# A change to a kernel

A Trainium2 kernel in raw Bass. Each change is traced through the code before it is run; then its result is given, and at the end why.

## The inputs

From the reference program:

~~~python
kernel_name = 'mk_metaformer_d2_conv_nchw512_r4_cc1b7e'
~~~

The reference program's inputs, by name, type and shape:

~~~text
x: float32 [2, 128, 64, 64]
L0_conv_w1: float32 [128, 1, 64, 1]
L0_conv_w2: float32 [128, 1, 1, 64]
L0_conv_g1: float32 [128]
L0_conv_b1: float32 [128]
L0_conv_g2: float32 [128]
L0_conv_b2: float32 [128]
L0_conv_lw1: float32 [256, 128]
L0_conv_lb1: float32 [256]
L0_conv_lw2: float32 [128, 256]
L0_conv_lb2: float32 [128]
L0_ffn_Wr: float32 [8, 128]
L0_ffn_br: float32 [8]
L0_ffn_W1: float32 [8, 128, 512]
L0_ffn_b1: float32 [8, 512]
L0_ffn_W2: float32 [8, 512, 128]
L0_ffn_b2: float32 [8, 128]
L1_conv_w1: float32 [8, 128]
L1_conv_b1: float32 [8]
L1_conv_w2: float32 [128, 8]
L1_conv_b2: float32 [128]
L1_ffn_gate_w: float32 [128, 8]
L1_ffn_gate_b: float32 [8]
L1_ffn_w1: float32 [8, 128, 512]
L1_ffn_b1: float32 [8, 512]
L1_ffn_w2: float32 [8, 512, 128]
L1_ffn_b2: float32 [8, 128]
~~~

## The kernel

This version passes the check below. Parts that the changes do not touch are left out, as marked.

~~~python
from contextlib import ExitStack, contextmanager
import numpy as np
import concourse.bass as bass
from concourse import mybir
ALU = mybir.AluOpType
ACT = mybir.ActivationFunctionType
AX = mybir.AxisListType
F32 = mybir.dt.float32
BF16 = mybir.dt.bfloat16
I32 = mybir.dt.int32
U32 = mybir.dt.uint32
P = 128
IMAGES, SIDE = 2, 64
TOKENS = SIDE * SIDE
BLOCKS = TOKENS // P
GROUP = 4
GROUPS = BLOCKS // GROUP
EXPERTS, CHOICES, HIDDEN = 8, 2, 512
CHUNKS = HIDDEN // P
PAIRS = CHOICES * TOKENS
SLOTS = 256
HALVES = SLOTS // P
TILES = (PAIRS - EXPERTS) // SLOTS + EXPERTS
EMPTY = 2 * PAIRS
RING = 4
KERNELS = 7
UNITS = 4
BIAS = CHUNKS + 1
# ... lines 29 to 34 stand in the diff
    def value(self, back=0):
        n = self.n - back
        return n if self.x is None else self.x + n
    def step(self, ins=None):
        self.n += 1
        if ins is not None:
            ins.then_inc(self.sem, 1)
    def wait(self, back=0):
        self.eng.wait_ge(self.sem, self.value(back))
@contextmanager
def rounds(eng, times, *counts):
    first = [c.n for c, _ in counts]
    with eng.Fori(0, times) as i:
        for c, per in counts:
            c.x = i * per
        yield i
    for (c, per), n in zip(counts, first):
        assert c.n - n == per, (c.sem, c.n - n, per)
# ... lines 53 to 63 stand in the diff
        n = (self.s + d) * per + (per if part is None else part)
        return n if self.i is None else self.i * (RING * per) + n
    def slot(self, n, d=0):
        return (self.s + d) % n
# ... lines 68 to 81 stand in the diff
          L1_ffn_b2, out):
    with ExitStack() as ctx:
# ... lines 84 to 87 left out
        def sem(name):
            return ctx.enter_context(nc.semaphore(name))
        xn_rows = [nc.dram_tensor(f"xn_rows{u}", [TOKENS, P], F32).ap() for u in range(UNITS)]
        y_rows = [nc.dram_tensor(f"y_rows{u}", [PAIRS, P], F32).ap() for u in range(UNITS)]
        state = [sb(f"state{b}", [P, TOKENS]) for b in range(IMAGES)]
        tok = [sb(f"tok{b}", [P, BLOCKS, P]) for b in range(IMAGES)]
        work = [sb(f"work{i}", [P, TOKENS]) for i in range(3)]
        work_tok = [w[:].rearrange("p (t c) -> p t c", t=BLOCKS) for w in work]
        ident = sb("ident", [P, P])
        ones = sb("ones", [P, P], BF16)
        before = sb("before", [P, P], BF16)
# ... lines 99 to 114 left out
        lw2T = sb("lw2T", [P, 2, P])
# ... lines 116 to 120 left out
        routerT = sb("routerT", [P, 2, EXPERTS])
# ... lines 122 to 126 left out
        mix_w1T = sb("mix_w1T", [P, EXPERTS])
        mix_w2 = sb("mix_w2", [P, EXPERTS])
        mix_w2T = sb("mix_w2T", [EXPERTS, P])
# ... lines 130 to 145 left out
        za = sb("za", [P, BLOCKS, EXPERTS])
        zb = sb("zb", [P, BLOCKS, EXPERTS])
        prob = sb("prob", [P, BLOCKS, EXPERTS])
# ... lines 149 to 165 left out
        tile_expert = [sb(f"tile_expert{i}", [P, TILES], I32) for i in range(2)]
        tile_rows = [sb(f"tile_rows{i}", [P, TILES, 2, HALVES]) for i in range(2)]
        tile_bias = [sb(f"tile_bias{i}", [P, TILES, BIAS]) for i in range(2)]
        gap = sb("gap", [P, 1])
        mix_h = sb("mix_h", [EXPERTS, 1])
        mix_s = sb("mix_s", [P, 4])
        mix_hot = sb("mix_hot", [P, 3, KERNELS])
        g_slot = sb("g_slot", [P, RING, HALVES], U32)
        s_slot = sb("s_slot", [P, RING, HALVES], U32)
        b_slot = sb("b_slot", [P, 2, BIAS])
        xg = sb("xg", [P, RING, HALVES, P])
        xT = sb("xT", [P, 2, SLOTS])
        w1s = sb("w1s", [P, RING, HIDDEN])
        w2s = sb("w2s", [P, RING, CHUNKS, P])
        hT = sb("hT", [P, 2, CHUNKS, SLOTS])
        yT = sb("yT", [P, 2, SLOTS])
        yr = sb("yr", [P, RING, HALVES, P])
# ... lines 183 to 186 left out
        turn_ps = ps("turn_ps", [P, 2, 512])
        acc_ps = ps("acc_ps", [P, 512])
        s_par = sem("params_loaded")
# ... lines 190 to 198 stand in the diff
        s_ln = sem("normalised_group_for_tensor")
        s_state = sem("state_for_tensor")
        s_exp_in = sem("exp_input_ready")
        s_exp = sem("exp_done")
        s_xn = sem("normalised_rows_ready")
        s_xn_st = [sem(f"normalised_rows_stored{u}") for u in range(UNITS)]
        s_table = sem("tile_tables_ready")
# ... lines 206 to 208 left out
        s_gath = [sem(f"gathered{i}") for i in range(RING)]
        s_w = [sem(f"weights_loaded{i}") for i in range(RING)]
# ... lines 211 to 218 left out
        s_scat = [sem(f"scattered{i}") for i in range(RING)]
        s_begun = sem("indirect_dmas_begun")
        s_buf = sem("work_buffers_free")
        s_y_in = [sem(f"expert_rows_loaded{u}") for u in range(UNITS)]
        s_out = sem("image_out_ready")
        s_done = sem("output_stored")
# ... lines 225 to 252 left out
        CONSTS = 14
        block = ctx.enter_context(nc.Block())
# ... lines 255 to 264 stand in the diff
                sp.dma_start(w2s[:, s, :, :], W2[layer][bass.ds(e, 1)].rearrange("a (p c) d -> (a p) c d", c=CHUNKS)) \
                    .then_inc(s_w[s], 16)
            def store_normalised(u):
# ... lines 268 to 281 stand in the diff
                    sp.wait_ge(s_scat[last.slot(RING, -d)], last.landed(-d, HALVES))
                sp.wait_ge(s_buf, u + 1)
# ... lines 284 to 289 stand in the diff
                    sp.dma_start(state[b][:, q * h:(q + 1) * h],
                                 x[b].rearrange("c h w -> c (h w)")[:, q * h:(q + 1) * h]).then_inc(s_x[b][q], 16)
# ... lines 292 to 307 stand in the diff
            big = dict(allow_small_or_imprecise_dtypes=True)
            pool.memset(ident[:], 0.0).then_inc(s_const, 1)
# ... lines 310 to 313 left out
            pool.affine_select(out=ident[:], in_=ident[:], compare_op=ALU.not_equal, fill=1.0, base=0,
                               pattern=[[-1, P]], channel_multiplier=1).then_inc(s_const, 1)
            pool.affine_select(out=before[:], in_=ones[:], compare_op=ALU.is_ge, fill=0.0, base=-1,
                               pattern=[[1, P]], channel_multiplier=-1).then_inc(s_const, 1)
            pool.affine_select(out=spread[:], in_=spread[:], compare_op=ALU.not_equal, fill=1.0, base=0,
                               pattern=[[P, IMAGES], [-1, IMAGES], [1, P]], channel_multiplier=-2).then_inc(s_const, 1)
            pool.memset(resets[:, :, 0:1], 0.0).then_inc(s_const, 1)
            pool.iota(lane[:], [[1, P]], base=0, channel_multiplier=0, **big).then_inc(s_const, 1)
            pool.iota(block_no[:], [[1, TILES * HALVES]], base=0, channel_multiplier=0, **big).then_inc(s_const, 1)
            pool.iota(tile_no[:], [[1, TILES]], base=0, channel_multiplier=0, **big).then_inc(s_const, 1)
            pool.iota(row_hi[:], [[TOKENS, CHOICES]], base=0, channel_multiplier=BLOCKS, **big).then_inc(s_const, 1)
            pool.iota(row_lo[:], [[1, BLOCKS]], base=1, channel_multiplier=0, **big).then_inc(s_const, 1)
            pool.iota(rank_no[:], [[-1, EXPERTS]], base=EXPERTS, channel_multiplier=0, **big).then_inc(s_const, 1)
            pool.iota(expert_no[:], [[1, EXPERTS]], base=0, channel_multiplier=0, **big).then_inc(s_const, 1)
            pool.iota(step_no[:], [[1, KERNELS]], base=0, channel_multiplier=0, **big).then_inc(s_const, 1)
            def gather(t, d):
                s = t.slot(RING, d)
# ... lines 331 to 337 stand in the diff
                s = t.slot(RING, d)
# ... lines 339 to 362 stand in the diff
                if t.old(d - 2):
                    act.wait_ge(s_h_ps, t.done(d - 2, 2))
# ... lines 365 to 376 stand in the diff
                    ins = act.activation(hT[:, s, c, :], h_ps[c // 2][:, c % 2, :], func, bias=b_slot[:, s, c:c + 1])
                    if c % 2:
                        ins.then_inc(s_h_sb, 1)
            def copy_y(t, d):
                s = t.slot(2, d)
                act.wait_ge(s_y_ps, t.done(d))
                if t.old(d - 2):
                    act.wait_ge(s_yr_ps, t.done(d - 2))
                act.activation(yT[:, s, :], yT_ps[:, 0:SLOTS], ACT.Identity, bias=b_slot[:, s, CHUNKS:BIAS]) \
# ... lines 386 to 411 stand in the diff
                    if t.has(0):
                        activate(t)
                    if t.has(-1):
# ... lines 415 to 440 stand in the diff
                for k in range(GROUP):
                    t = group * GROUP + k
                    mm = pe.transpose(bank[:, k * P:(k + 1) * P], source(t), ident[:])
                mm.then_inc(s_turned, 1)
            def channel(b):
                return lambda t: state[b][:, t * P:(t + 1) * P]
            def router_products(b, layer, group):
                for k in range(GROUP):
                    t = group * GROUP + k
# ... lines 450 to 456 stand in the diff
                for g in range(GROUPS):
# ... lines 458 to 468 stand in the diff
                    pe.wait_ge(s_hot, u * CHOICES + k + 1)
                    for t in range(BLOCKS):
                        mm = pe.matmul(acc_ps[:, 0:2 * n], hot_lane[:, t, :], hot_block[:, t, :, :]
                                       .rearrange("p a q -> p (a q)"), start=(k == 0 and t == 0),
                                       stop=(k == CHOICES - 1 and t == BLOCKS - 1))
                    mm.then_inc(s_hot_used, 1)
            ready = [0]
            def wait_ready():
                ready[0] += 1
                pe.wait_ge(s_ready, ready[0])
            def turn_x(t, d):
                pe.wait_ge(s_gath[t.slot(RING, d)], t.landed(d, HALVES))
                if t.old(d - 1):
                    pe.wait_ge(s_xt_sb, t.done(d - 1))
                for h in range(HALVES):
                    mm = pe.transpose(xT_ps[:, h * P:(h + 1) * P], xg[:, t.slot(RING, d), h, :], ident[:])
                mm.then_inc(s_xt_ps, 1)
            def up(t):
                pe.wait_ge(s_xt_sb, t.done())
                pe.wait_ge(s_w[t.slot(RING)], t.landed(0, 2))
                for c in range(CHUNKS):
                    if c % 2 == 0 and t.old(-1):
                        pe.wait_ge(s_h_sb, t.done(-1, 2, c // 2 + 1))
# ... lines 492 to 495 left out
            def down(t, d):
                s = t.slot(2, d)
                if t.old(d - 1):
                    pe.wait_ge(s_y_sb, t.done(d - 1))
                for c in range(CHUNKS):
                    if c % 2 == 0:
                        pe.wait_ge(s_h_sb, t.done(d, 2, c // 2 + 1))
                    mm = pe.matmul(yT_ps[:, 0:SLOTS], w2s[:, t.slot(RING, d), c, :], hT[:, s, c, :],
                                   start=(c == 0), stop=(c == CHUNKS - 1))
                mm.then_inc(s_y_ps, 1)
            def turn_y(t, d):
                s = t.slot(2, d)
                pe.wait_ge(s_y_sb, t.done(d))
                if t.old(d - 1):
                    pe.wait_ge(s_yr_sb, t.done(d - 1))
# ... lines 511 to 518 stand in the diff
                    if t.has(0):
                        up(t)
                    if t.has(-1):
# ... lines 522 to 528 stand in the diff
            for j in range(2):
                pe.transpose(bank[:, j * P:(j + 1) * P], lw1[:, j, :], ident[:])
                mm = pe.transpose(bank[:, (2 + j) * P:(3 + j) * P], lw2[:, j, :], ident[:])
            mm.then_inc(s_turned, 1)
            bank = use()
# ... lines 534 to 537 left out
            pe.transpose(bank[:, 3 * P + EXPERTS:3 * P + 2 * EXPERTS], bias2[1][:], ident[0:EXPERTS, 0:EXPERTS]) \
                .then_inc(s_turned, 1)
            wait_ready()
            bank = use()
            for layer in range(2):
                mm = pe.transpose(bank[:, layer * EXPERTS:(layer + 1) * EXPERTS], router[:, layer, :],
                                  ident[0:EXPERTS, 0:EXPERTS])
            mm.then_inc(s_turned, 1)
            ln = [0]
            def turn_back(source, groups=range(GROUPS)):
                for g in groups:
                    ln[0] += 1
                    pe.wait_ge(s_ln, ln[0])
                    turn_blocks(source, g)
            for b in range(IMAGES):
                for g in range(GROUPS):
                    if g % (GROUPS // 2) == 0:
                        pe.wait_ge(s_x[b][g // (GROUPS // 2)], 16)
# ... lines 556 to 563 left out
            mm.then_inc(s_turned, 1)
            wait_ready()
            bank = use()
            for j in range(2):
                mm = pe.matmul(bank[:, j * IMAGES:(j + 1) * IMAGES], lw1T[:, j, :], gates[:, 0, :], start=True, stop=True)
            mm.then_inc(s_turned, 1)
            wait_ready()
            bank = use()
            for j in range(2):
                mm = pe.matmul(bank[:, 0:IMAGES], lw2T[:, j, :], hid[:, j, :], start=(j == 0), stop=(j == 1))
            mm.then_inc(s_turned, 1)
            wait_ready()
            bank = use()
            pe.transpose(bank[0:IMAGES, 0:P], gates[:, 1, :], ident[:]).then_inc(s_turned, 1)
# ... lines 578 to 602 stand in the diff
            turned = Count(s_turned, dve)
            def op(ins):
                own.step(ins)
                own.wait()
            def read(n=None):
                bank = turned.n % 2
                turned.step()
                turned.wait()
                return turn_ps[:, bank, :]
# ... lines 612 to 624 left out
                op(dve.scalar_tensor_tensor(v, v, 1.0 / (2 * n), tmp, ALU.mult, ALU.add))
                op(dve.tensor_scalar(v, v, eps, None, ALU.add))
# ... lines 627 to 649 stand in the diff
                        at = i * GROUP + g
                        ins = dve.tensor_scalar(dst[:, bass.ds(at, 1), :].rearrange("p a c -> p (a c)"),
                                                src[:, bass.ds(at, 1), :].rearrange("p a c -> p (a c)"),
                                                mean[:, bass.ds(at, 1)], rstd[:, bass.ds(at, 1)],
                                                ALU.subtract, ALU.mult)
                    if signal:
                        ins.then_inc(s_ln, 1)
                    else:
                        own.step(ins)
                if not signal:
# ... lines 660 to 672 stand in the diff
            dve.tensor_copy(mix_w2T[:], bank[0:EXPERTS, 2 * P:3 * P])
            for layer in range(2):
                at = 3 * P + layer * EXPERTS
# ... lines 676 to 688 stand in the diff
                normalise(tok[b], tok[b], True)
                to_channels(work[b])
                img = work[b][:].rearrange("p (h w) -> p h w", h=SIDE)
                mul = work[2][:].rearrange("p (h w) -> p h w", h=SIDE)
# ... lines 693 to 706 left out
                op(dve.tensor_scalar(line, line, 0.0, None, ALU.max))
            op(dve.tensor_tensor(lines[:, 0, :, :], lines[:, 0, :, :], lines[:, 1, :, :], ALU.mult))
# ... lines 709 to 725 stand in the diff
            dve.tensor_scalar(soft_s[:, 1:2], soft_s[:, 0:1], -1.0, None, ALU.mult).then_inc(s_exp_in, 1)
            dve.wait_ge(s_exp, 1)
# ... lines 728 to 738 stand in the diff
                op(dve.tensor_reduce(top[:, 1, :], src[:], AX.X, ALU.max))
                op(dve.tensor_tensor(zb[:], src[:], bc(top[:, 1, :].unsqueeze(2), [P, BLOCKS, EXPERTS]), ALU.is_ge))
# ... lines 741 to 744 left out
            def route(u):
                layer, b = divmod(u, IMAGES)
                hot = u % 2
                to_tokens(b)
                token_stats(1e-5)
                if u:
                    dve.wait_ge(s_xn_st[u - 1], 16)
                normalise(tok[b], work_tok[0], False)
                dve.sem_inc(s_xn, 1)
# ... lines 754 to 756 left out
                dve.sem_inc(s_acc_free, 1)
                op(dve.tensor_tensor(z[:], z[:], bc(router_b[:, layer, :].unsqueeze(1), [P, BLOCKS, EXPERTS]), ALU.add))
                op(dve.tensor_reduce(top[:, 0, :], z[:], AX.X, ALU.max))
                dve.tensor_tensor(za[:], z[:], bc(top[:, 0, :].unsqueeze(2), [P, BLOCKS, EXPERTS]), ALU.subtract) \
                    .then_inc(s_exp_in, 1)
                one_hot_top(z, 0)
                first = chosen[:, 0, :, :].rearrange("p e t -> p t e")
                op(dve.scalar_tensor_tensor(z[:], first, -3.0e38, z[:], ALU.mult, ALU.add))
                one_hot_top(z, 1)
                dve.tensor_tensor(chosen_any[:], chosen[:, 0, :, :], chosen[:, 1, :, :], ALU.add).then_inc(s_ready, 1)
                dve.wait_ge(s_exp, u + 2)
                op(dve.tensor_reduce(top[:, 2, :], prob[:], AX.X, ALU.add))
                op(dve.reciprocal(top[:, 2, :], top[:, 2, :]))
                op(dve.tensor_tensor(prob[:], prob[:], bc(top[:, 2, :].unsqueeze(2), [P, BLOCKS, EXPERTS]), ALU.mult))
                for k in range(CHOICES):
                    op(dve.tensor_tensor(za[:], prob[:], chosen[:, k, :, :].rearrange("p e t -> p t e"), ALU.mult))
                    op(dve.tensor_reduce(share[b][:, k, :], za[:], AX.X, ALU.add))
                if layer == 0:
                    op(dve.tensor_tensor(top[:, 3, :], share[b][:, 0, :], share[b][:, 1, :], ALU.add))
                    op(dve.reciprocal(top[:, 3, :], top[:, 3, :]))
                    op(dve.tensor_tensor(share[b][:], share[b][:], bc(top[:, 3, :].unsqueeze(1), [P, CHOICES, BLOCKS]),
# ... lines 778 to 787 stand in the diff
                op(dve.tensor_scalar(n_tiles_i[:], counts, float(SLOTS - 1), None, ALU.add))
# ... lines 789 to 830 left out
                dve.sem_inc(s_acc_free, 1)
# ... lines 832 to 839 left out
                dve.sem_inc(s_table, 1)
            def combine(u):
                b = u % IMAGES
                dve.sem_inc(s_buf, 1)
                dve.wait_ge(s_y_in[u], 16 * CHOICES)
                for k in range(CHOICES):
                    last = k == CHOICES - 1 and u >= IMAGES
                    with rounds(dve, GROUPS, (own, 0 if last else 1)) as i:
                        for g in range(GROUP):
                            at = i * GROUP + g
                            one = tok[b][:, bass.ds(at, 1), :].rearrange("p a c -> p (a c)")
                            ins = dve.scalar_tensor_tensor(
                                one, work_tok[1 + k][:, bass.ds(at, 1), :].rearrange("p a c -> p (a c)"),
                                share[b][:, k, bass.ds(at, 1)], one, ALU.mult, ALU.add)
                        if last:
                            ins.then_inc(s_ln, 1)
                        else:
                            own.step(ins)
                    if not last:
                        own.wait()
            def mix(b):
                with rounds(dve, GROUPS, (own, 1)) as i:
                    for g in range(GROUP):
                        at = i * GROUP + g
                        ins = dve.bn_stats(stats[:, bass.ds(at, 1), :].rearrange("p a s -> p (a s)"),
                                     tok[b][:, bass.ds(at, 1), :].rearrange("p a c -> p (a c)"))
# ... lines 866 to 872 stand in the diff
                    ap = tok[b][:, bass.ds(i * GROUP, GROUP), :]
                    dve.tensor_tensor(ap, ap, work_tok[0][:, bass.ds(i * GROUP, GROUP), :], ALU.add).then_inc(s_ln, 1)
                to_channels(state[b])
                op(dve.tensor_reduce(gap[:], work[1][:], AX.X, ALU.add))
# ... lines 877 to 887 stand in the diff
                op(dve.tensor_scalar(mix_s[:, 3:4], mix_s[:, 1:2], 1.0, mix_s[:, 0:1], ALU.add, ALU.subtract))
# ... lines 889 to 892 left out
                op(dve.scalar_tensor_tensor(state[b][:], work[1][:], mix_hot[:, 0, 0:1], state[b][:], ALU.mult, ALU.add))
                pool_in = work[1][:].rearrange("p (h w) -> p h w", h=SIDE)
                across = work[2][:].rearrange("p (h w) -> p h w", h=SIDE)
                last, edge = SIDE - 1, SIDE - 2
                def grow(k):
                    dve.tensor_tensor(across[:, :, 1:last], pool_in[:, :, 0:edge], pool_in[:, :, 2:SIDE], ALU.max)
                    op(dve.tensor_copy(across[:, :, 0:SIDE:last], pool_in[:, :, 1:last:edge - 1]))
                    if k == 1:
                        op(dve.tensor_tensor(across, across, pool_in, ALU.max))
                    dve.tensor_tensor(pool_in[:, 1:last, :], across[:, 0:edge, :], across[:, 2:SIDE, :], ALU.max)
                    op(dve.tensor_copy(pool_in[:, 0:SIDE:last, :], across[:, 1:last:edge - 1, :]))
                    if k == 1:
                        op(dve.tensor_tensor(pool_in, across, pool_in, ALU.max))
                    ins = dve.scalar_tensor_tensor(state[b][:], work[1][:], mix_hot[:, 0, k:k + 1], state[b][:],
                                                   ALU.mult, ALU.add)
                    op(ins)
                for k in range(1, KERNELS):
# ... lines 910 to 920 stand in the diff
                to_channels(state[b])
                dve.sem_inc(s_out, 1)
# ... lines 923 to 926 left out
def kernel(**inputs):
# ... lines 928 to 930 left out
    arrays, args = {}, {}
    for name in _INS:
        a = np.ascontiguousarray(inputs[name])
        arrays[f"in_{name}"] = a
        args[name] = nc.dram_tensor(f"in_{name}", a.shape, mybir.dt.from_np(a.dtype), kind="ExternalInput").ap()
# ... lines 936 to 939 left out
~~~

## The check

Each version is built for the chip and then run in the instruction-level simulator with its race detector on. The run must end, and the outputs must be finite and agree with the reference within bounds. A version can fail by a data race, a semaphore race, a deadlock, NaN or inf, wrong values, a read of memory that it has not written, or a refusal by the build. The simulator fills memory that was never written with NaN and refuses most reads of bytes that still belong to an earlier tile.

## Change 1, to the kernel above

~~~diff
--- before.py
+++ after.py
@@ -29,6 +29,16 @@
 PEEL = 7
 AHEAD = 4
 TURNS = (TILES - AHEAD - PEEL) // RING
+RUNS = [(0, 1), (2,), (3,)]
+WHEN = [
+    [(7, "route_turn", 1), (11, "route_store", 1), (11, "route_slots", 1), (15, "route_invert", 1)],
+    [(0, "outputs", 0), (11, "mix_turn", 0), (15, "mix_score", 0), (35, "route_turn", 2), (39, "route_store", 2),
+     (39, "route_slots", 2), (39, "route_invert", 2)],
+    [(0, "outputs", 1), (11, "mix_turn", 1), (15, "mix_score", 1), (35, "route_turn", 3), (39, "route_store", 3),
+     (39, "route_slots", 3), (39, "route_invert", 3)],
+    [(0, "outputs", 2), (11, "last_turn", 0), (15, "last_store", 0), (39, "outputs", 3), (39, "last_turn", 1),
+     (39, "last_store", 1)],
+]
 class Count:
     def __init__(self, sem=None, eng=None, start=0):
         self.sem, self.eng, self.n, self.x = sem, eng, start, None
@@ -53,11 +63,16 @@
         c.x, c.n = None, n + per * times
 class Tile:
     def __init__(self, unit, j, i=None):
-        self.unit, self.at, self.s, self.i = unit, j, unit * TILES + j, i
-    def j(self, d=0):
-        return self.at + d if self.i is None else self.i * RING + (self.at + d)
+        self.s, self.i = unit * TILES + j, i
+        run = next(r for r in RUNS if unit in r)
+        self.first, self.last = run[0] * TILES, (run[-1] + 1) * TILES - 1
+        self.loop_unit, self.loop_at = unit, j
+    def at(self, d=0):
+        if self.i is not None:
+            return self.loop_unit, self.i * RING + (self.loop_at + d)
+        return divmod(self.s + d, TILES)
     def has(self, d=0):
-        return self.i is not None or 0 <= self.at + d < TILES
+        return self.i is not None or self.first <= self.s + d <= self.last
     def old(self, d):
         return self.s + d >= 0
     def done(self, d=0, per=1, part=None):
@@ -68,14 +83,38 @@
     def landed(self, d=0, each=1):
         n = ((self.s + d) // RING + 1) * 16 * each
         return n if self.i is None else self.i * (16 * each) + n
-def tile_steps(eng, unit, step):
+def tile_steps(eng, unit, step, between):
+    def insert(j):
+        if j in between:
+            between[j]()
+    insert(0)
     for j in range(PEEL):
         step(Tile(unit, j))
-    with eng.Fori(0, TURNS) as i:
-        for k in range(RING):
-            step(Tile(unit, PEEL + k, i))
-    for j in range(PEEL + TURNS * RING, TILES + 2):
+    j = PEEL
+    while j < PEEL + TURNS * RING:
+        insert(j)
+        end = j + RING
+        while end < PEEL + TURNS * RING and end not in between:
+            end += RING
+        with eng.Fori(0, (end - j) // RING) as i:
+            for k in range(RING):
+                step(Tile(unit, j + k, i))
+        j = end
+    insert(j)
+    for j in range(j, TILES + 2 * ends_run(unit)):
         step(Tile(unit, j))
+    insert(TILES)
+def begins_run(u):
+    return any(u == r[0] for r in RUNS)
+def ends_run(u):
+    return any(u == r[-1] for r in RUNS)
+def plan(u, **work):
+    found = {}
+    for at, name, *args in WHEN[u]:
+        if name in work:
+            before = found.get(at)
+            found[at] = (lambda before=before, f=work[name], args=args: (before and before(), f(*args)))
+    return found
 def build(nc, x, L0_conv_w1, L0_conv_w2, L0_conv_g1, L0_conv_b1, L0_conv_g2, L0_conv_b2, L0_conv_lw1, L0_conv_lb1,
           L0_conv_lw2, L0_conv_lb2, L0_ffn_Wr, L0_ffn_br, L0_ffn_W1, L0_ffn_b1, L0_ffn_W2, L0_ffn_b2, L1_conv_w1,
           L1_conv_b1, L1_conv_w2, L1_conv_b2, L1_ffn_gate_w, L1_ffn_gate_b, L1_ffn_w1, L1_ffn_b1, L1_ffn_w2,
@@ -190,9 +229,9 @@
         s_x = [[sem(f"image{b}_part{q}_loaded") for q in range(2)] for b in range(IMAGES)]
         s_const = sem("constants_made")
         s_own = sem("vector_steps")
-        s_own_a = sem("scalar_steps")
+        s_bias = sem("bias_slot_set")
         s_turned = sem("turn_bank_filled")
-        s_freed = sem("turn_bank_freed")
+        s_freed = [sem(f"turn_bank{i}_freed") for i in range(2)]
         s_acc = sem("acc_bank_filled")
         s_acc_free = sem("acc_bank_freed")
         s_ready = sem("vector_result_for_tensor")
@@ -255,10 +294,11 @@
         @block.sync
         def _(sp):
             def load_weights(t, d):
-                layer, i = divmod(t.unit, IMAGES)
+                unit, at = t.at(d)
+                layer, i = divmod(unit, IMAGES)
                 if t.old(d - RING):
                     sp.wait_ge(s_y_ps, t.done(d - RING))
-                e = sp.value_load(tile_expert[i][0:1, bass.ds(t.j(d), 1)], min_val=0, max_val=EXPERTS - 1)
+                e = sp.value_load(tile_expert[i][0:1, bass.ds(at, 1)], min_val=0, max_val=EXPERTS - 1)
                 s = t.slot(RING, d)
                 sp.dma_start(w1s[:, s, :], W1[layer][bass.ds(e, 1)].rearrange("a d f -> (a d) f")) \
                     .then_inc(s_w[s], 16)
@@ -268,14 +308,6 @@
                 sp.wait_ge(s_xn, u + 1)
                 sp.dma_start(xn_rows[u].rearrange("(p t) c -> p t c", t=BLOCKS), work_tok[0]) \
                     .then_inc(s_xn_st[u], 16)
-            def weights(u):
-                sp.wait_ge(s_table, u + 1)
-                for d in range(AHEAD - 1):
-                    load_weights(Tile(u, 0), d)
-                def step(t):
-                    if t.has(AHEAD - 1):
-                        load_weights(t, AHEAD - 1)
-                tile_steps(sp, u, step)
             def load_outputs(u):
                 last = Tile(u, TILES - 1)
                 for d in range(RING):
@@ -284,6 +316,21 @@
                 for k in range(CHOICES):
                     sp.dma_start(work_tok[1 + k], y_rows[u].rearrange("(k p t) c -> k p t c", k=CHOICES, t=BLOCKS)[k]) \
                         .then_inc(s_y_in[u], 16)
+            def store_image(b):
+                sp.wait_ge(s_out, b + 1)
+                sp.dma_start(out[b].rearrange("c h w -> c (h w)"), state[b][:]).then_inc(s_done, 16)
+            def weights(u):
+                if begins_run(u):
+                    sp.wait_ge(s_table, u + 1)
+                    for d in range(AHEAD - 1):
+                        load_weights(Tile(u, 0), d)
+                def step(t):
+                    if t.has(AHEAD - 1):
+                        if t.i is None and t.at(AHEAD - 1) == (u + 1, 0):
+                            sp.wait_ge(s_table, u + 2)
+                        load_weights(t, AHEAD - 1)
+                tile_steps(sp, u, step, plan(u, route_store=store_normalised, outputs=load_outputs,
+                                             last_store=store_image))
             for b in range(IMAGES):
                 for q in range(2):
                     h = TOKENS // 2
@@ -292,16 +339,9 @@
                 if b == 0:
                     for to, source in small:
                         sp.dma_start(to, source).then_inc(s_par, 16)
-            for layer in range(2):
-                for b in range(IMAGES):
-                    store_normalised(2 * layer + b)
-                for b in range(IMAGES):
-                    weights(2 * layer + b)
-                for b in range(IMAGES):
-                    load_outputs(2 * layer + b)
-                    if layer:
-                        sp.wait_ge(s_out, b + 1)
-                        sp.dma_start(out[b].rearrange("c h w -> c (h w)"), state[b][:]).then_inc(s_done, 16)
+            store_normalised(0)
+            for u in range(UNITS):
+                weights(u)
             sp.wait_ge(s_done, 16 * IMAGES)
         @block.gpsimd
         def _(pool):
@@ -331,7 +371,7 @@
                 pool.wait_ge(s_g_idx, t.done(d))
                 pool.sem_inc(s_begun, 1)
                 for h in range(HALVES):
-                    pool.indirect_dma_start(xg[:, s, h, :], None, xn_rows[t.unit],
+                    pool.indirect_dma_start(xg[:, s, h, :], None, xn_rows[t.at(d)[0]],
                                             bass.IndirectOffsetOnAxis(ap=g_slot[:, s, h:h + 1], axis=0)) \
                         .then_inc(s_gath[s], 16)
             def scatter(t, d):
@@ -339,24 +379,42 @@
                 pool.wait_ge(s_yr_sb, t.done(d))
                 pool.sem_inc(s_begun, 1)
                 for h in range(HALVES):
-                    pool.indirect_dma_start(y_rows[t.unit], bass.IndirectOffsetOnAxis(ap=s_slot[:, s, h:h + 1], axis=0),
+                    pool.indirect_dma_start(y_rows[t.at(d)[0]],
+                                            bass.IndirectOffsetOnAxis(ap=s_slot[:, s, h:h + 1], axis=0),
                                             yr[:, s, h, :], None, bounds_check=PAIRS - 1, oob_is_err=False) \
                         .then_inc(s_scat[s], 16)
             for u in range(UNITS):
-                pool.wait_ge(s_xn_st[u], 16)
-                for d in range(AHEAD - 1):
-                    gather(Tile(u, 0), d)
+                if begins_run(u):
+                    pool.wait_ge(s_xn_st[u], 16)
+                    for d in range(AHEAD - 1):
+                        gather(Tile(u, 0), d)
                 def step(t):
                     if t.has(AHEAD - 1):
+                        if t.i is None and t.at(AHEAD - 1) == (u + 1, 0):
+                            pool.wait_ge(s_xn_st[u + 1], 16)
                         gather(t, AHEAD - 1)
                     if t.has(-2):
                         scatter(t, -2)
-                tile_steps(pool, u, step)
+                tile_steps(pool, u, step, plan(u))
         @block.scalar
         def _(act):
-            own = Count(s_own_a, act)
+            turned = Count(s_turned, act)
+            def copy_turned(to, source=lambda bank: bank):
+                n = turned.n
+                with rounds(act, GROUPS // 2, (turned, 2)) as i:
+                    turned.step()
+                    turned.step()
+                    turned.wait()
+                    act.activation(to(i * 2 + 1), source(turn_ps[:, (n + 1) % 2, :]), ACT.Copy) \
+                        .then_inc(s_freed[(n + 1) % 2], 1)
+            def to_tokens(b):
+                copy_turned(lambda g: tok[b][:, bass.ds(g * GROUP, GROUP), :],
+                            lambda bank: bank.rearrange("p (t c) -> p t c", t=GROUP))
+            def to_channels(dst):
+                copy_turned(lambda g: dst[:, bass.ds(g * 512, 512)])
             def set_gather(t, d):
-                act.activation(g_slot[:, t.slot(RING, d), :], tile_rows[t.unit % 2][:, bass.ds(t.j(d), 1), 0, :]
+                unit, at = t.at(d)
+                act.activation(g_slot[:, t.slot(RING, d), :], tile_rows[unit % 2][:, bass.ds(at, 1), 0, :]
                                .rearrange("p a h -> p (a h)"), ACT.Copy).then_inc(s_g_idx, 1)
             def copy_x(t, d):
                 act.wait_ge(s_xt_ps, t.done(d))
@@ -365,12 +423,13 @@
                 act.activation(xT[:, t.slot(2, d), :], xT_ps[:, 0:SLOTS], ACT.Copy).then_inc(s_xt_sb, 1)
             def activate(t):
                 s = t.slot(2)
+                unit, at = t.at()
                 if t.old(-2):
                     act.wait_ge(s_y_sb, t.done(-2))
-                own.step(act.activation(b_slot[:, s, :], tile_bias[t.unit % 2][:, bass.ds(t.j(), 1), :]
-                                        .rearrange("p a n -> p (a n)"), ACT.Copy))
-                act.wait_ge(s_own_a, own_value(t))
-                func = ACT.Gelu if t.unit // IMAGES else ACT.Gelu_apprx_tanh
+                act.activation(b_slot[:, s, :], tile_bias[unit % 2][:, bass.ds(at, 1), :]
+                               .rearrange("p a n -> p (a n)"), ACT.Copy).then_inc(s_bias, 1)
+                act.wait_ge(s_bias, t.done())
+                func = ACT.Gelu if unit // IMAGES else ACT.Gelu_apprx_tanh
                 for c in range(CHUNKS):
                     if c % 2 == 0:
                         act.wait_ge(s_h_ps, t.done(0, 2, c // 2 + 1))
@@ -386,26 +445,36 @@
                     .then_inc(s_y_sb, 1)
             def copy_rows(t, d):
                 s = t.slot(RING, d)
+                unit, at = t.at(d)
                 if t.old(d - RING):
                     act.wait_ge(s_scat[s], t.landed(d - RING, HALVES))
-                act.activation(s_slot[:, s, :], tile_rows[t.unit % 2][:, bass.ds(t.j(d), 1), 1, :]
+                act.activation(s_slot[:, s, :], tile_rows[unit % 2][:, bass.ds(at, 1), 1, :]
                                .rearrange("p a h -> p (a h)"), ACT.Copy)
                 act.wait_ge(s_yr_ps, t.done(d))
                 act.activation(yr[:, s, :, :], yr_ps[:, 0:HALVES, :], ACT.Copy).then_inc(s_yr_sb, 1)
-            base = [0]
-            def own_value(t):
-                return t.done() + base[0]
+            def route_slots(u):
+                act.wait_ge(s_exp_in, 2 + u)
+                act.activation(prob[:], za[:], ACT.Exp).then_inc(s_exp, 1)
+                turned.n += 2
+            def route_turn(u):
+                to_tokens(u % IMAGES)
+            def mix_turn(b):
+                to_channels(work[1])
+                to_channels(state[b])
+            def mix_score(b):
+                turned.n += 2
+            def last_turn(b):
+                to_channels(state[b])
             def tiles(u):
-                act.wait_ge(s_table, u + 1)
-                base[0] = own.n - u * TILES
-                for d in range(AHEAD):
-                    if Tile(u, 0).old(d - RING):
-                        pass
-                    set_gather(Tile(u, 0), d)
-                first = Tile(u, 0)
-                copy_x(first, 0)
+                if begins_run(u):
+                    act.wait_ge(s_table, u + 1)
+                    for d in range(AHEAD):
+                        set_gather(Tile(u, 0), d)
+                    copy_x(Tile(u, 0), 0)
                 def step(t):
                     if t.has(AHEAD):
+                        if t.i is None and t.at(AHEAD) == (u + 1, 0):
+                            act.wait_ge(s_table, u + 2)
                         set_gather(t, AHEAD)
                     if t.has(1):
                         copy_x(t, 1)
@@ -415,26 +484,27 @@
                         copy_y(t, -1)
                     if t.has(-2):
                         copy_rows(t, -2)
-                n = own.n
-                tile_steps(act, u, step)
-                own.n = n + TILES
+                tile_steps(act, u, step, plan(u, route_turn=route_turn, route_slots=route_slots, mix_turn=mix_turn,
+                                              mix_score=mix_score, last_turn=last_turn))
+            turned.n += 3
+            for b in range(IMAGES):
+                to_tokens(b)
+                to_channels(work[b])
             act.wait_ge(s_exp_in, 1)
             act.activation(soft[:, 1, :], soft[:, 0, :], ACT.Exp, bias=soft_s[:, 1:2], accum_out=soft_s[:, 2:3]) \
                 .then_inc(s_exp, 1)
-            for layer in range(2):
-                for b in range(IMAGES):
-                    act.wait_ge(s_exp_in, 2 + 2 * layer + b)
-                    act.activation(prob[:], za[:], ACT.Exp).then_inc(s_exp, 1)
-                for b in range(IMAGES):
-                    tiles(2 * layer + b)
+            turned.n += 5
+            route_turn(0)
+            route_slots(0)
+            for u in range(UNITS):
+                tiles(u)
         @block.tensor
         def _(pe):
-            turn = Count(s_freed, pe)
-            acc = Count(s_acc_free, pe)
+            used = [0]
             def use():
-                n = turn.n
-                turn.n += 1
-                pe.wait_ge(s_freed, n + 1)
+                n = used[0]
+                used[0] += 1
+                pe.wait_ge(s_freed[n % 2], n // 2 + 1)
                 return turn_ps[:, n % 2, :]
             def turn_blocks(source, group, to_tokens=True):
                 bank = use()
@@ -450,7 +520,7 @@
                     mm = pe.matmul(acc_ps[:, t * EXPERTS:(t + 1) * EXPERTS], channel(b)(t), routerT[:, layer, :],
                                    start=True, stop=True)
                 return mm
-            def route(u):
+            def route_turn(u):
                 layer, b = divmod(u, IMAGES)
                 pe.wait_ge(s_state, u + 1)
                 pe.wait_ge(s_acc_free, 2 * u + 1)
@@ -458,11 +528,13 @@
                     turn_blocks(channel(b), g)
                     mm = router_products(b, layer, g)
                 mm.then_inc(s_acc, 1)
+            def route_slots(u):
                 wait_ready()
                 for lhs in (before, ones):
                     bank = use()
                     pe.matmul(bank[:, 0:EXPERTS * BLOCKS], lhs[:], chosen_any[:].rearrange("p e t -> p (e t)"),
                               start=True, stop=True).then_inc(s_turned, 1)
+            def route_invert(u):
                 pe.wait_ge(s_acc_free, 2 * u + 2)
                 n = TILES * HALVES
                 for k in range(CHOICES):
@@ -511,8 +583,21 @@
                 for h in range(HALVES):
                     mm = pe.transpose(yr_ps[:, h, :], yT[:, s, h * P:(h + 1) * P], ident[:])
                 mm.then_inc(s_yr_ps, 1)
+            def mix_turn(b):
+                turn_back(lambda t: work_tok[0][:, t, :])
+                turn_back(lambda t: tok[b][:, t, :])
+            def mix_score(b):
+                wait_ready()
+                bank = use()
+                pe.matmul(bank[0:EXPERTS, 0:1], mix_w1T[:], gap[:], start=True, stop=True).then_inc(s_turned, 1)
+                wait_ready()
+                bank = use()
+                pe.matmul(bank[:, 0:1], mix_w2T[:], mix_h[:], start=True, stop=True).then_inc(s_turned, 1)
+            def last_turn(b):
+                turn_back(lambda t: tok[b][:, t, :])
             def tiles(u):
-                turn_x(Tile(u, 0), 0)
+                if begins_run(u):
+                    turn_x(Tile(u, 0), 0)
                 def step(t):
                     if t.has(1):
                         turn_x(t, 1)
@@ -522,7 +607,9 @@
                         down(t, -1)
                     if t.has(-2):
                         turn_y(t, -2)
-                tile_steps(pe, u, step)
+                tile_steps(pe, u, step, plan(u, route_turn=route_turn, route_slots=route_slots,
+                                             route_invert=route_invert, mix_turn=mix_turn, mix_score=mix_score,
+                                             last_turn=last_turn))
             pe.wait_ge(s_const, CONSTS + 2)
             pe.wait_ge(s_par, 16 * len(small))
             bank = use()
@@ -578,25 +665,11 @@
             wait_ready()
             bank = use()
             pe.transpose(bank[:, 0:IMAGES], soft[:, 2, :], ident[0:IMAGES, 0:IMAGES]).then_inc(s_turned, 1)
-            for b in range(IMAGES):
-                route(b)
-            for b in range(IMAGES):
-                tiles(b)
-            for b in range(IMAGES):
-                turn_back(lambda t: work_tok[0][:, t, :])
-                turn_back(lambda t: tok[b][:, t, :])
-                wait_ready()
-                bank = use()
-                pe.matmul(bank[0:EXPERTS, 0:1], mix_w1T[:], gap[:], start=True, stop=True).then_inc(s_turned, 1)
-                wait_ready()
-                bank = use()
-                pe.matmul(bank[:, 0:1], mix_w2T[:], mix_h[:], start=True, stop=True).then_inc(s_turned, 1)
-            for b in range(IMAGES):
-                route(2 + b)
-            for b in range(IMAGES):
-                tiles(2 + b)
-            for b in range(IMAGES):
-                turn_back(lambda t: tok[b][:, t, :])
+            route_turn(0)
+            route_slots(0)
+            route_invert(0)
+            for u in range(UNITS):
+                tiles(u)
         @block.vector
         def _(dve):
             own = Count(s_own, dve)
@@ -627,23 +700,33 @@
             def token_stats(eps):
                 moments(stats[:], P // 2, mean[:], var[:], tmp_s[:], eps)
                 rsqrt(var[:], rstd[:], tmp_s[:])
+            def copied(n=None):
+                for i in range(2):
+                    dve.wait_ge(s_freed[i], (turned.n + 1 - i) // 2 + 1)
             def to_tokens(b):
-                with rounds(dve, GROUPS // 2, (turned, 2)) as i:
+                n = turned.n
+                with rounds(dve, GROUPS // 2, (turned, 2), (own, 2)) as i:
                     for k in range(2):
-                        bank = read()
-                        at = i * (2 * GROUP) + k * GROUP
-                        dve.tensor_copy(tok[b][:, bass.ds(at, GROUP), :], bank.rearrange("p (t c) -> p t c", t=GROUP))
+                        s, at = (n + k) % 2, i * (2 * GROUP) + k * GROUP
+                        if k == 0:
+                            bank = read()
+                            dve.tensor_copy(tok[b][:, bass.ds(at, GROUP), :],
+                                            bank.rearrange("p (t c) -> p t c", t=GROUP)).then_inc(s_freed[s], 1)
+                        else:
+                            turned.step()
+                        dve.wait_ge(s_freed[s], i + ((n + k) // 2 + 2))
                         for g in range(GROUP):
                             ins = dve.bn_stats(stats[:, bass.ds(at + g, 1), :].rearrange("p a s -> p (a s)"),
-                                               bank[:, g * P:(g + 1) * P])
-                        ins.then_inc(s_freed, 1)
-                dve.wait_ge(s_freed, 2 + turned.n)
+                                               tok[b][:, bass.ds(at + g, 1), :].rearrange("p a c -> p (a c)"))
+                        own.step(ins)
+                own.wait()
             def to_channels(dst):
+                n = turned.n
                 with rounds(dve, GROUPS // 2, (turned, 2)) as i:
-                    for k in range(2):
-                        bank = read()
-                        dve.tensor_copy(dst[:, bass.ds(i * 1024 + k * 512, 512)], bank).then_inc(s_freed, 1)
-                dve.wait_ge(s_freed, 2 + turned.n)
+                    bank = read()
+                    dve.tensor_copy(dst[:, bass.ds(i * 1024, 512)], bank).then_inc(s_freed[n % 2], 1)
+                    turned.step()
+                copied()
             def normalise(src, dst, signal):
                 with rounds(dve, GROUPS, (own, 0 if signal else 1)) as i:
                     for g in range(GROUP):
@@ -660,13 +743,14 @@
                     own.wait()
             def bc(ap, shape):
                 return ap.to_broadcast(shape)
-            dve.sem_inc(s_freed, 2)
+            for i in range(2):
+                dve.sem_inc(s_freed[i], 1)
             dve.sem_inc(s_acc_free, 1)
             dve.wait_ge(s_const, CONSTS + 2)
             dve.wait_ge(s_par, 16 * len(small))
             bank = read()
             dve.tensor_copy(lw1T[:].rearrange("p a j -> p (a j)"), bank[:, 0:2 * P])
-            dve.tensor_copy(lw2T[:].rearrange("p a j -> p (a j)"), bank[:, 2 * P:4 * P]).then_inc(s_freed, 1)
+            dve.tensor_copy(lw2T[:].rearrange("p a j -> p (a j)"), bank[:, 2 * P:4 * P]).then_inc(s_freed[(turned.n - 1) % 2], 1)
             bank = read()
             dve.tensor_copy(router[:, 1, :], bank[0:EXPERTS, 0:P])
             dve.tensor_copy(mix_w1T[:], bank[:, P:P + EXPERTS])
@@ -676,13 +760,13 @@
                 op(dve.tensor_copy(bias[layer][:, CHUNKS, :], bank[:, at:at + EXPERTS]))
             for layer in range(2):
                 ins = dve.tensor_copy(bias[layer][:, 0:CHUNKS, :], bias1[layer][:].rearrange("p e c -> p c e"))
-            ins.then_inc(s_freed, 1)
+            ins.then_inc(s_freed[(turned.n - 1) % 2], 1)
             op(dve.tensor_reduce(router_sum[:], router[:], AX.X, ALU.add))
             op(dve.tensor_scalar(router_sum[:], router_sum[:], -1.0 / P, None, ALU.mult))
             dve.tensor_scalar(router[:, 0, :], router[:, 0, :], router_sum[:, 0:1], None, ALU.add)
             dve.tensor_scalar(router[:, 1, :], router[:, 1, :], router_sum[:, 1:2], None, ALU.add).then_inc(s_ready, 1)
             bank = read()
-            dve.tensor_copy(routerT[:].rearrange("p l e -> p (l e)"), bank[:, 0:2 * EXPERTS]).then_inc(s_freed, 1)
+            dve.tensor_copy(routerT[:].rearrange("p l e -> p (l e)"), bank[:, 0:2 * EXPERTS]).then_inc(s_freed[(turned.n - 1) % 2], 1)
             for b in range(IMAGES):
                 to_tokens(b)
                 token_stats(1e-6)
@@ -709,17 +793,17 @@
             dve.tensor_reduce(dots[:], lines[:, 0, :, :], AX.X, ALU.add).then_inc(s_ready, 1)
             bank = read()
             op(dve.tensor_copy(gates[:, 0, :], bank[:, 0:IMAGES]))
-            dve.sem_inc(s_freed, 1)
+            dve.sem_inc(s_freed[(turned.n - 1) % 2], 1)
             dve.sem_inc(s_ready, 1)
             bank = read()
             op(dve.tensor_tensor(hid[:], bank[:, 0:2 * IMAGES].rearrange("p (a b) -> p a b", a=2),
                                  bc(lb1[:].unsqueeze(2), [P, 2, IMAGES]), ALU.add))
             dve.sem_inc(s_ready, 1)
-            dve.sem_inc(s_freed, 1)
+            dve.sem_inc(s_freed[(turned.n - 1) % 2], 1)
             bank = read()
             op(dve.tensor_scalar(gates[:, 1, :], bank[:, 0:IMAGES], lb2[:], None, ALU.add))
             dve.sem_inc(s_ready, 1)
-            dve.sem_inc(s_freed, 1)
+            dve.sem_inc(s_freed[(turned.n - 1) % 2], 1)
             bank = read()
             op(dve.tensor_copy(soft[:, 0, :], bank[0:IMAGES, 0:P]))
             op(dve.tensor_reduce(soft_s[:, 0:1], soft[:, 0, :], AX.X, ALU.max))
@@ -728,11 +812,11 @@
             op(dve.reciprocal(soft_s[:, 3:4], soft_s[:, 2:3]))
             op(dve.tensor_scalar(soft[:, 2, :], soft[:, 1, :], soft_s[:, 3:4], None, ALU.mult))
             dve.sem_inc(s_ready, 1)
-            dve.sem_inc(s_freed, 1)
+            dve.sem_inc(s_freed[(turned.n - 1) % 2], 1)
             bank = read()
             op(dve.tensor_copy(gates[:, 2, :], bank[:, 0:IMAGES]))
-            dve.sem_inc(s_freed, 1)
-            for b in range(IMAGES):
+            dve.sem_inc(s_freed[(turned.n - 1) % 2], 1)
+            def gate(b):
                 dve.scalar_tensor_tensor(state[b][:], work[b][:], gates[:, 2, b:b + 1], state[b][:],
                                          ALU.mult, ALU.add).then_inc(s_state, 1)
             def one_hot_top(src, k):
@@ -778,10 +862,10 @@
                                          ALU.mult))
                 bank = read()
                 op(dve.tensor_copy(prefix[:].rearrange("p e t -> p (e t)"), bank[:, 0:EXPERTS * BLOCKS]))
-                dve.sem_inc(s_freed, 1)
+                dve.sem_inc(s_freed[(turned.n - 1) % 2], 1)
                 bank = read()
                 op(dve.tensor_copy(total[:].rearrange("p e t -> p (e t)"), bank[:, 0:EXPERTS * BLOCKS]))
-                dve.sem_inc(s_freed, 1)
+                dve.sem_inc(s_freed[(turned.n - 1) % 2], 1)
                 op(dve.tensor_tensor_scan(upto[:].rearrange("p e t -> p (e t)"), resets[:].rearrange("p e t -> p (e t)"),
                                           total[:].rearrange("p e t -> p (e t)"), 0.0, ALU.mult, ALU.add))
                 counts = upto[:, :, BLOCKS - 1]
@@ -866,7 +950,7 @@
                     own.step(ins)
                 own.wait()
                 token_stats(1e-6)
-                dve.wait_ge(s_xn_st[1], 16)
+                dve.wait_ge(s_xn_st[1 + b], 16)
                 normalise(tok[b], work_tok[0], True)
                 to_channels(work[1])
                 with rounds(dve, GROUPS) as i:
@@ -877,11 +961,11 @@
                 dve.tensor_scalar(gap[:], gap[:], 1.0 / TOKENS, None, ALU.mult).then_inc(s_ready, 1)
                 bank = read()
                 op(dve.tensor_scalar(mix_h[:], bank[0:EXPERTS, 0:1], mix_b1[:], 0.0, ALU.add, ALU.max))
-                dve.sem_inc(s_freed, 1)
+                dve.sem_inc(s_freed[(turned.n - 1) % 2], 1)
                 dve.sem_inc(s_ready, 1)
                 bank = read()
                 op(dve.tensor_scalar(mix_s[:, 0:1], bank[:, 0:1], mix_b2[:], 0.0, ALU.add, ALU.max))
-                dve.sem_inc(s_freed, 1)
+                dve.sem_inc(s_freed[(turned.n - 1) % 2], 1)
                 op(dve.tensor_scalar(mix_hot[:, 0, :], step_no[:], mix_s[:, 0:1], None, ALU.is_le))
                 op(dve.tensor_reduce(mix_s[:, 1:2], mix_hot[:, 0, 1:KERNELS - 1], AX.X, ALU.add))
                 op(dve.tensor_tensor(mix_s[:, 2:3], mix_s[:, 0:1], mix_s[:, 1:2], ALU.subtract))
@@ -910,11 +994,11 @@
                     grow(k)
                 dve.sem_inc(s_state, 1)
             for b in range(IMAGES):
+                gate(b)
                 route(b)
             for b in range(IMAGES):
                 combine(b)
                 mix(b)
-            for b in range(IMAGES):
                 route(2 + b)
             for b in range(IMAGES):
                 combine(2 + b)
~~~

### Trace

1. Hunks in order.
- `RUNS`, `WHEN`: a schedule of named work at tile indices 0, 7, 11, 15, 35 and 39.
- `Tile`: tiles run across units; `at()` returns (unit, index), and `has` uses run bounds.
- `tile_steps`, `plan`: Fori loops split at inserts.
- Semaphores: `s_own_a` becomes `s_bias`; `s_freed` becomes one per turn bank.
- Sync: `load_weights` takes its unit from `at(d)`; stores and `load_outputs` move into the plan.
- Pool: `xn_rows` and `y_rows` are chosen by `t.at(d)[0]`; there is a new `s_xn_st[u + 1]` wait.
- Scalar: copies odd turn groups into `tok`, `work` and `state`; its own `turned` counter.
- Tensor: `use()` waits per bank; route is split into three; mix and last turns are inserted.
- Vector: even copies only, `bn_stats` from `tok`, `copied()`, `gate(b)` next to `route(b)`, `s_xn_st[1 + b]`, mix and route interleaved.

2. Loop bounds. TILES = 8184 // 256 + 8 = 39, and TURNS = (39-4-7)//4 = 7, so the looped range is 7 to 34. Keys 11 and 15 fall on 7+4k; key 35 is met by `insert(j)` after the while loop, and key 39 by `insert(TILES)`. In unit 0, Scalar runs 7..10, 11..34, then 35..38. In a loop the largest index is 34+4 = 38, so `loop_unit` is always right. Slots depend on s mod 4 or 2, and a trip adds 4. `done` and `landed` still grow by 4*per and 16*each. The arithmetic holds.

3. Crossing from unit 0 to 1. Unit 0 stops after step 38. Scalar's `set_gather(t, 4)` meets (1,0) at step 35, outside a loop, and waits `s_table >= 2`. Sync and Pool meet it at 36, waiting on `s_table` 2 and `s_xn_st[1]`. Steps 36..38 gather tiles 0..2 of unit 1, and `turn_x(t,1)`/`copy_x(t,1)` at 38 cover tile 0. Nothing is issued twice, since `begins_run(1)` is false. Unit 1 runs to step 40, where `at(-2)` is (1,38). Complete.

4. Bank semaphores. Each starts at 1. `use()` number n waits for n//2+1, the initial one plus the n//2 earlier frees of that bank. In `to_tokens`, Vector frees group 2i and Scalar 2i+1, by increments attached to the reads. Vector waits `i + ((n+k)//2+2)`: with n=3, i=0 these are bank 1 >= 3 and bank 0 >= 4, uses 3 and 4 being the second on bank 1 and the third on bank 0. A last trip, i=3, gives 6 and 7, for uses 9 and 10. `copied()` asks (n+1)//2+1 and n//2+1, the full counts. Could a Scalar increment stand in for a Vector one? The next free of a bank needs Tensor to refill it, which waits for the previous free. That dependency rules out the substitution.

5. Bank parity on Scalar. It skips 3 set-up reads, then 16 groups per image, then 5 gate reads, 8 for `route_turn`, 2 for `route_slots`, 16 for `mix_turn`, 2 for `mix_score`. Vector reads are 3, 16, 16, 5 (gates 0, hid, gates 1, soft, gates 2), 8, 2, with 16+2 per mix. The totals agree. Scalar reads bank (n+1)%2 only after `s_turned` reaches n+2+2i, while Vector reads the other bank. The Trainium skill's PSUM page makes a collision a matter of one bank and quadrant, and here the banks differ.

6. New Scalar writes into `tok[b]`. Who read these bytes before? For route(2), Vector's mix(0) reads of `tok[0]` end before `s_state` reaches 3; Tensor waits on that before transposing, and Scalar waits on `s_turned`. Tensor's own earlier reads precede in its program order, and the page on TensorE says matmuls complete in that order. Vector's `bn_stats` of the odd group follows `wait_ge(s_freed[s], ...)`. Both sides are ordered.

7. Scalar writes to `work[1]` in mix. Vector's combine reads close with `own.wait()`; then `s_ln`, Tensor's transposes and `s_turned` lead to Scalar. `tensor_reduce(gap)` follows `copied()`. The next `load_outputs(1)` waits `s_buf >= 2`, incremented after mix(0) and route(2). In the last combine there is no `own.wait()`, but Scalar writes only `state[b]`, and Tensor reads `tok[b]` after `s_ln`.

8. `gate(1)` now follows route(0). It reads `work[1]`; printed route lines write only `work_tok[0]`, which `gate(0)` has already read. Whether `hot_lane` or `hot_block` share `work` is in omitted lines. `s_state` gives 1 and 2 in order, and route(1) awaits `s_xn_st[0]` before rewriting `work[0]`.

9. `work[0]` later: mix(0) waits `s_xn_st[1]`, route(2) writes it and store 2 reads it; mix(1) must wait for `s_xn_st[2]`, and `1 + b` gives 2. Route(3) waits `s_xn_st[2]` too, and Tensor's reads in mix(1) were finished for `copied()`.

10. Table buffers. Route(2) writes index 0 while unit 1 uses index 1. Do unit 0 readers finish? combine(0) needs `s_y_in[0]`, which needs the last four scatters landed; Scalar's `s_slot`, bias and gather copies precede those, and Sync's `value_load`s precede its DMA. Route(3) is separated from unit 1 by outputs 1 likewise.

11. Deadlock test, unit 1 start. Sync stops at step 0 for scatter of tile 38 of unit 0, issued by Pool at unit 1 step 1. Weights through tile 2 of unit 1 are already issued. Tensor needs tile 1's weights for step 1, then `turn_y(-2)` handles tile 38. Scalar and Pool have no insert before. Outputs land, combine(0) runs, and `mix_turn` at 11 gets its `s_ln`. No cycle appears there.

12. Deadlock test, route(1). Tensor at 7 waits `s_state` 2 and `s_acc_free` 3 (1+2 after route(0)). Scalar at 7 copies; Sync stores at 11 after `s_xn` 2. At 11 Scalar waits `s_exp_in` 3, which needs only Tensor's work at 7. Tensor at 15 needs `s_acc_free` 4 and `s_hot`; Vector may wait for Scalar's exp at 11, and Scalar reaches it from Tensor's finished steps through 10. Unit 2 starts after `s_table` 3, whose route(2) pieces sit at 35 and 39 of unit 1. In unit 3, key 11 gives `s_out` 1 before Sync's key 15. Key 39 handles outputs 3, then the store. `s_ready` and `s_ln` orders match Vector's: route 0, 1, mix 0, route 2, mix 1, route 3, last 0, 1.

13. Slot reuse. `set_gather` of tile t+4 comes after `copy_x(t)`, which waited for Tensor's read of xg, so the gather into that slot is safe even without its own wait. `copy_rows` still waits `s_scat` for the slot's previous pair, so the scatters of two tiles never overlap on one semaphore. `s_bias` counts one per tile, so `t.done()` is exact. `y_rows` index 0 is read only after both halves of the last four tiles reach multiples of 32.

14. Weighing. No printed line yields a fault. The riskiest new access is Vector's `bn_stats` of the `tok` groups that Scalar wrote, closed by `dve.wait_ge(s_freed[s], i + ((n + k) // 2 + 2))`. Residual risk lies in omitted route lines and in the expression `(i * 2 + 1) * GROUP` on Scalar. The forecast is a pass.

Verdict before the run: it passes the check (chance of passing: 84 in 100).

### Result

The version passed the check.

## Why change 1 passed

A near version deadlocked:

~~~text
DeadlockException: Deadlock detected!
simulate(): machine quiescent with 17 timeline(s) still parked — deadlock:
  core 0 I-1012: parked on SemWait { wait: SyncWait { sync_type: semaphore, id: 123, ant_name: Some("tile_tables_ready"), wait_mode: sem_ge_imm, wait_value: Some(4), wait_reg: None }, receive_overhead_ns: 0 }
  core 0 I-11611: parked on SemWait { wait: SyncWait { sync_type: semaphore, id: 117, ant_name: Some("exp_done"), wait_mode: sem_ge_imm, wait_value: Some(5), wait_reg: None }, receive_overhead_ns: 7 }
[cut]
~~~

From that version to this one:

~~~diff
--- before.py
+++ after.py
@@ -30,4 +30,5 @@
 AHEAD = 4
 TURNS = (TILES - AHEAD - PEEL) // RING
+RUNS = [(0, 1), (2,), (3,)]
 WHEN = [
     [(7, "route_turn", 1), (11, "route_store", 1), (11, "route_slots", 1), (15, "route_invert", 1)],
@@ -64,5 +65,6 @@
     def __init__(self, unit, j, i=None):
         self.s, self.i = unit * TILES + j, i
-        self.first, self.last = unit // IMAGES * IMAGES * TILES, (unit // IMAGES + 1) * IMAGES * TILES - 1
+        run = next(r for r in RUNS if unit in r)
+        self.first, self.last = run[0] * TILES, (run[-1] + 1) * TILES - 1
         self.loop_unit, self.loop_at = unit, j
     def at(self, d=0):
@@ -100,7 +102,11 @@
         j = end
     insert(j)
-    for j in range(j, TILES + 2 * (unit % IMAGES)):
+    for j in range(j, TILES + 2 * ends_run(unit)):
         step(Tile(unit, j))
     insert(TILES)
+def begins_run(u):
+    return any(u == r[0] for r in RUNS)
+def ends_run(u):
+    return any(u == r[-1] for r in RUNS)
 def plan(u, **work):
     found = {}
@@ -315,5 +321,5 @@
                 sp.dma_start(out[b].rearrange("c h w -> c (h w)"), state[b][:]).then_inc(s_done, 16)
             def weights(u):
-                if u % IMAGES == 0:
+                if begins_run(u):
                     sp.wait_ge(s_table, u + 1)
                     for d in range(AHEAD - 1):
@@ -379,5 +385,5 @@
                         .then_inc(s_scat[s], 16)
             for u in range(UNITS):
-                if u % IMAGES == 0:
+                if begins_run(u):
                     pool.wait_ge(s_xn_st[u], 16)
                     for d in range(AHEAD - 1):
@@ -461,5 +467,5 @@
                 to_channels(state[b])
             def tiles(u):
-                if u % IMAGES == 0:
+                if begins_run(u):
                     act.wait_ge(s_table, u + 1)
                     for d in range(AHEAD):
@@ -591,5 +597,5 @@
                 turn_back(lambda t: tok[b][:, t, :])
             def tiles(u):
-                if u % IMAGES == 0:
+                if begins_run(u):
                     turn_x(Tile(u, 0), 0)
                 def step(t):
~~~

The riskiest place is the border from unit 2 to unit 3. `WHEN[2]` turns the tokens for route 3 at 35 but puts `(39, "route_slots", 3)`, the Scalar `Exp`, after the unit's steps. Vector needs that `Exp` (`dve.wait_ge(s_exp, u + 2)`, 5 for u = 3) before `route(3)` reaches its `dve.sem_inc(s_table, 1)`, the fourth.

`RUNS = [(0, 1), (2,), (3,)]` makes unit 2 end its run. At step 35 `t.has(AHEAD)` then asks for a tile beyond `self.last` and is false, so Scalar drains through step 40, runs `route_slots(3)`, and only then waits for table 4 in `tiles(3)`.

The near version paired units 2 and 3. At step 35 its Scalar met `t.at(AHEAD) == (3, 0)` and waited for `s_table` 4 ahead of the `Exp`. The message fits: one instruction is parked on `tile_tables_ready` 4, another on `exp_done` 5. The first need not be Scalar's: Sync has the same wait at step 36, before its `route_store` at 39, and the message names no engine.

Units 0 and 1 can stay joined because route 1 sits at 7, 11 and 15, before the crossing at 35. The rule comes from the code: a queue must not wait for a result before its own instruction that the result needs. The passing simulator run proves nothing about a chip.

The trace in hindsight. The forecast was right. Step 12 comes nearest to the deciding order: it puts route 1's pieces before the crossing and finds the 1 to 2 border after `s_table` 3. It never traces the unit 2 to 3 border, where route 3 sits at 35 and 39 and the split run matters, so the main risk stayed unexamined.

One statement is false. Step 12: `s_exp_in` 3 "needs only Tensor's work at 7"; Vector's `to_tokens` also waits `s_freed` for Scalar's own four odd-group copies at 7, which stand earlier in Scalar's queue.

Steps 8 and 14 left `hot_lane`, `hot_block` and other omitted route lines open. The pass settles those doubts for this simulator check.

To carry over. When tile pipelines are joined across units, find the first step that looks ahead into the next unit on each queue, and check at every border that the work producing that unit's table stands earlier in the same queue.
